# A change to a kernel

A Trainium2 kernel in raw Bass. Each change is traced through the code before it is run; then its result is given, and at the end why.

## The inputs

The reference program's inputs, by name, type and shape:

~~~text
x: float32 [2048, 256]
adj: float32 [2048, 2048]
L0_gnn_weight: float32 [256, 256]
L0_gnn_bias: float32 [256]
L0_gnn_node_w: float32 [256, 1]
L0_gnn_edge_w: float32 [256, 256]
L0_ffn_gate_w: float32 [4, 256]
L0_ffn_thr_w: float32 [1, 256]
L0_ffn_fc1_w: float32 [4, 256, 256]
L0_ffn_lora_A: float32 [4, 256, 16]
L0_ffn_lora_B: float32 [4, 16, 256]
L0_ffn_fc2_w: float32 [4, 256, 256]
L1_gnn_Wks: float32 [8, 256, 64]
L1_gnn_Wqs: float32 [8, 256, 64]
L1_gnn_Wvs: float32 [8, 256, 64]
L1_gnn_Wo: float32 [8, 64, 256]
L1_ffn_expert_weights: float32 [8, 256, 256]
L1_ffn_expert_biases: float32 [8, 256]
L1_ffn_mixer_w: float32 [8, 256]
L1_ffn_mixer_b: float32 [8]
~~~

## The kernel

This version passes the check below. Parts that the changes do not touch are left out, as marked.

~~~python
from contextlib import ExitStack, contextmanager
import numpy as np
import concourse.bass as bass
from concourse import mybir
F32 = mybir.dt.float32
F16 = mybir.dt.float16
BF16 = mybir.dt.bfloat16
ALU = mybir.AluOpType
ACT = mybir.ActivationFunctionType
AX = mybir.AxisListType
RMAX = bass.bass_isa.ReduceOp.max
RADD = bass.bass_isa.ReduceOp.add
P = 128
STAGES = 4
class Tally:
    def __init__(self, eng, sem):
        self.eng, self.sem, self.n = eng, sem, 0
    def add(self, ins):
        ins.then_inc(self.sem, 1)
        self.n = self.n + 1
        return ins
    def wait(self):
        self.eng.wait_ge(self.sem, self.n)
    @contextmanager
    def loop(self, count, per):
        start = self.n
        with self.eng.Fori(0, count) as i:
            self.n = start + i * per
            yield i
        self.n = start + count * per
def product_pair(value):
    a = np.arange(1024, 2048, dtype=np.float64) / 1024
    b = (value / a).astype(np.float16).astype(np.float64)
    n = int(np.argmin(np.abs(a * b - value)))
    return float(a[n]), float(b[n])
def gnn_moe_program(nc, x, adj, w_gnn0, g_bias, w_ffn0, lora_a, lora_bt, fc2, w_gnn1, wo, w_ffn1, expert_biases, mixer_b, out):
# ... lines 37 to 42 stand in the diff
    TPC = C // P
    E, _, R = lora_a.shape
    ER = E * R
    HD = 64
    H = wo.shape[0] // HD
    NE = expert_biases.shape[0]
    EPS = 1e-5
    WS = 64.0
# ... lines 51 to 53 left out
    with ExitStack() as ctx:
        def sem(name):
            return ctx.enter_context(nc.semaphore(name))
        def sems(name, n):
            return [sem(f"{name}{i}") for i in range(n)]
        def sb(name, shape, dt=F32):
            return ctx.enter_context(nc.sbuf_tensor(name, shape, dt))
        X = sb("X", [P, NT, D])
        MASK = sb("MASK", [P, NT, N], BF16)
        arena = sb("arena", [P, 121 * 256])
        def area(kib, words, dt=F32):
            a = arena[:, int(kib * 256):int(kib * 256) + words]
            return a if dt == F32 else a.bitcast(dt)
        def xt_area(kib):
            return area(kib, KD * N, F16).rearrange("p (h k n) -> p h k n", h=2, k=KD)
        xt_low = xt_area(0)
        XT = [(xt_low[:, 0], xt_low[:, 1])] * 3 + [(xt_area(81)[:, 0], xt_area(81)[:, 1])]
        def weights(kib_stage, kib_parts, cols):
            stage = area(kib_stage, KD * cols).rearrange("p (k n) -> p k n", k=KD)
# ... lines 73 to 79 stand in the diff
        SUP = area(32, NT * D).rearrange("p (t n) -> p t n", t=NT)
        PROB = [area(48 + 8 * s, N) for s in range(2)]
        PROBT = [area(64 + 8 * s, N) for s in range(2)]
        ADJ = [area(80 + 8 * s, N) for s in range(2)]
        MROW = [area(96 + 4 * s, N // 2, BF16) for s in range(2)]
# ... lines 85 to 96 stand in the diff
        PF = [area(113 + 2 * s, C) for s in range(4)]
        PH = [area(s, C // 2, F16) for s in range(4)]
        PL = [area(4 + s, C // 2, F16) for s in range(4)]
        MJUNK = [area(12 + b, C // 2, BF16) for b in range(2)]
        ATS = [area(0 + 2 * s, C) for s in range(2)]
        ATTT = [area(4 + 2 * s, C) for s in range(2)]
# ... lines 103 to 109 stand in the diff
        eye_a = sb("eye_a", [P, P], F16)
        eye_b = sb("eye_b", [P, P], F16)
        ones = sb("ones", [P, P], F16)
        gbias = area(114, D)
        mbias = sb("mbias", [P, NE])
        STATS = sb("STATS", [P, NT, 6])
        small = sb("small", [P, 6, NT])
        MEAN, VAR, RSTD, SD, TA, TB = (small[:, i, :] for i in range(6))
# ... lines 118 to 122 left out
        RSUM = sb("RSUM", [P, 2])
        RSC = sb("RSC", [P, 4])
        LG = sb("LG", [P, NT, 8])
        GW = sb("GW", [P, NT, 8])
        GS = sb("GS", [P, 4, NT])
# ... lines 128 to 136 stand in the diff
        PS = [ctx.enter_context(nc.psum_tensor(f"PS{b}", [P, C], F32)) for b in range(8)]
        dve_done = sem("dve_done")
        x_in, small_in = sem("x_in"), sem("small_in")
        w_in, w_high, w_low = sem("w_in"), sem("w_high"), sem("w_low")
        ident_zero, ident_ready, consts_ready = sem("ident_zero"), sem("ident_ready"), sem("consts_ready")
        var_ready, std_ready = sem("var_ready"), sem("std_ready")
        xn_ready, xn_transposed = sems("xn_ready", 2), sems("xn_transposed", 2)
        xh_ready, xl_ready = sems("xh_ready", 2), sems("xl_ready", 2)
        h_psum, hh_ready, hl_ready = sems("h_psum", 2), sems("hh_ready", 2), sems("hl_ready", 2)
        sup_psum, sup_copied, z_copied = sems("sup_psum", 2), sems("sup_copied", 2), sems("z_copied", 2)
        z_max, z_allmax, z_neg, z_exp, z_sum = (sem(f"z_{n}") for n in ("max", "allmax", "neg", "exp", "sum"))
        adj_in, mask_ready, mask_stored = sems("adj_in", 2), sems("mask_ready", 2), sems("mask_stored", 2)
        e_ready, e_read = sems("e_ready", NCH), sems("e_read", NCH)
        nmax_ready, p_ready = sems("nmax_ready", 2), sems("p_ready", 2)
        pt_psum, pt_ready = sems("pt_psum", 2), sems("pt_ready", 2)
        o_ready, o_read = sems("o_ready", 2), sems("o_read", 2)
        x_ready = sem("x_ready")
        bt_zero, f0_in = sem("bt_zero"), sem("f0_in")
# ... lines 155 to 161 stand in the diff
        stack_in, row_ones = sems("stack_in", 2), sem("row_ones")
        rmax_psum, rmax_read = sems("rmax_psum", 2), sems("rmax_read", 2)
        rmax_ready, rneg_ready, rrow_psum, rrow_ready = (sem(n) for n in ("rmax_ready", "rneg_ready", "rrow_psum", "rrow_ready"))
# ... lines 165 to 171 stand in the diff
        y_psum, y_read, y_tile = sem("y_psum"), sems("y_read", 4), sem("y_tile")
# ... lines 173 to 179 stand in the diff
        adj_tiles = adj.rearrange("(t p) n -> t p n", p=P)
        LAG = 3
        SHIFT = 7
# ... lines 183 to 188 left out
        def _(sp):
            def load_weights(layer, w):
                sp.dma_start(W[layer][0], w.rearrange("(k p) n -> p k n", p=P)).then_inc(w_in, 16)
# ... lines 192 to 195 left out
            with sp.Fori(0, HT) as it:
                for s in range(2):
                    sp.wait_ge(mask_ready[s], it + 1)
                    sp.dma_start(ADJ[s], adj_tiles[2 * it + s, :, :]).then_inc(adj_in[s], 16)
                for s in range(2):
                    sp.wait_ge(mask_ready[s], it + 2)
                    sp.dma_start(MASK[:, 2 * it + s, :], MROW[s]).then_inc(mask_stored[s], 16)
            def cut(n):
                if STAGES == n:
                    sp.wait_ge(x_ready, n)
# ... lines 206 to 225 stand in the diff
                    for part in range(2):
                        sp.dma_start(QK[q, part, bass.ds(2 * pair, 2), :, :].rearrange("h d n -> (h d) n"),
                                     QKS[q][part]).then_inc(qk_stored[q], 16)
            def load_stack(h, s):
                for tile, at, q, part in ((KS, 0, 1, 0), (KS, HD, 1, 1), (QD, 0, 0, 0), (QD, HD, 0, 0),
                                          (QL, 0, 0, 1), (KO, 0, 1, 0)):
                    sp.dma_start(tile[s][at:at + HD, :], QK[q, part, h, :, :]).then_inc(stack_in[s], 16)
# ... lines 233 to 236 left out
            with sp.Fori(1, H // 2) as pair:
                for s in range(2):
                    sp.wait_ge(st_ready[3], 32 * pair + 16 * s - 16)
                    load_stack(2 * pair + s, s)
            sp.dma_start(WO, wo.rearrange("(k p) n -> p k n", p=P)).then_inc(wo_in, 16)
# ... lines 242 to 247 stand in the diff
            with sp.Fori(0, NT) as t:
                sp.wait_ge(y_tile, t + 1)
                sp.dma_start(out_tiles[:, t, :], X[:, t, :]).then_inc(stored, 16)
            sp.wait_ge(stored, 16 * NT)
        @block.gpsimd
        def _(pool):
# ... lines 254 to 260 left out
            def node_max():
                pool.wait_ge(z_max, 1)
                nc.gpsimd.partition_all_reduce(zs[:, 1:2], zs[:, 0:1], P, RMAX).then_inc(z_allmax, 1)
                pool.wait_ge(z_exp, 1)
                nc.gpsimd.partition_all_reduce(zs[:, 4:5], zs[:, 3:4], P, RADD).then_inc(z_sum, 1)
            node_max()
            if STAGES < 2:
# ... lines 268 to 275 stand in the diff
            nc.gpsimd.memset(V[:, :, :, HD:HD + 1], 1.0).then_inc(v_ones, 1)
            pool.wait_ge(v_ones, 1)
            for q in range(2):
                pool.wait_ge(qk_stored[q], 32 * H // 2 + 1)
            for n, (rows, value) in enumerate(((KO[0][HD:P, :], 0.0), (QL[0][HD:P, :], 0.0), (KO[1][HD:P, :], 0.0),
                                               (QL[1][HD:P, :], 0.0), (KO[0][HD:HD + 1, :], 1.0), (KO[1][HD:HD + 1, :], 1.0))):
# ... lines 282 to 309 stand in the diff
                return
            pool.wait_ge(x_ready, 3)
            nc.gpsimd.memset(BB, 0.0).then_inc(eb_zero, 1)
        @block.tensor
        def _(pe):
            def split_product(ps, left, right, last_of=None):
                n = 0
                for k in range(KD):
                    for a, b in ((0, 0), (0, 1), (1, 0)):
                        n += 1
                        last = pe.matmul(ps, left(a, k), right(b, k), start=(n == 1), stop=(n == 3 * KD),
# ... lines 321 to 335 stand in the diff
            pe.wait_ge(consts_ready, 1)
            transpose_nodes(0)
            xt, w = XT[0], W[0][1:]
            with pe.Fori(0, NCH) as c:
                for o in range(KD):
# ... lines 341 to 353 left out
            def edge_output(it, s):
                t = 2 * it + s
                def transposes(g):
                    pe.wait_ge(pt_ready[g % 2], 2 * t + g // 2 + 1)
                    for q in range(TPC):
                        j = g * TPC + q
                        last = pe.transpose(PS[4 + g % 2][:, q * P:(q + 1) * P], PROB[s][:, j * P:(j + 1) * P], identf[:, :])
                    last.then_inc(pt_psum[g % 2], 1)
                def products(g):
                    pe.wait_ge(pt_ready[g % 2], 2 * t + g // 2 + 2)
                    for q in range(TPC):
                        j = g * TPC + q
                        last = pe.matmul(PS[6 + s][:, 0:D], PROBT[s][:, j * P:(j + 1) * P], SUP[:, j, :],
# ... lines 367 to 386 left out
            edge_output(HT - 1, 0)
            edge_output(HT - 1, 1)
            if STAGES < 2:
                return
            pe.wait_ge(x_ready, 1)
# ... lines 392 to 428 stand in the diff
            transpose_nodes(2)
            xt, w = XT[2], W[2][1:]
            with pe.Fori(0, H // 2) as pair:
                for q in range(2):
                    pe.wait_ge(qk_low[q], NCH * pair + 1)
# ... lines 434 to 451 left out
            def max_row(n, parity, more=True):
                pe.wait_ge(rneg_ready, n + 1)
                pe.wait_ge(rmax_read[0], 8 * (n + 1) + (2 if more else 1))
                for r in range(TPC):
                    last = pe.matmul(PS[MAX_BANKS[0]][HD:HD + 1, r * P:(r + 1) * P], MNEG[:, parity, r:r + 1], identf[:, :],
                                     start=True, stop=True, skip_group_check=True)
                last.then_inc(rrow_psum, 1)
            def scores(u, s, ic, j):
# ... lines 460 to 463 left out
                ps, cols, keys = PS[ST_BANKS[b]], slice(ic * C, (ic + 1) * C), slice(j * P, (j + 1) * P)
# ... lines 465 to 469 left out
                for q in range(TPC):
                    last = pe.matmul(ps[:, q * P:(q + 1) * P], MASK[:, ic * TPC + q, keys], identb[:, :],
                                     start=False, stop=(q == TPC - 1), skip_group_check=True)
                last.then_inc(st_ready[b], 1)
            def products(head, u, j):
                pe.wait_ge(pl_ready[j % 4], u * 4 + j // 4 + 1)
                for q in range(TPC):
                    if j == 0 and q % 2 == 0:
                        pe.wait_ge(att_read[q // 2], u + 1)
                    o, at, rows = PS[O_BANKS[q // 2]], (q % 2) * VW, slice(q * P, (q + 1) * P)
                    pe.matmul(o[:, at:at + VW], PH[j % 4][:, rows], V[:, j, head, :], start=(j == 0 and q % 2 == 0),
                              stop=False, skip_group_check=True)
                    last = pe.matmul(o[:, at:at + HD + 1], PL[j % 4][:, rows], V[:, j, head, 0:HD + 1], start=False,
# ... lines 483 to 511 left out
            with pe.Fori(0, H // 2 - 1) as pair:
                for s in range(2):
                    head = 2 * pair + s
# ... lines 515 to 517 left out
            for s in range(2):
                head = H - 2 + s
# ... lines 520 to 526 left out
            with pe.Fori(0, HT) as it:
                for s in range(2):
                    pe.wait_ge(att_copied[s], it + 1)
                    pe.wait_ge(at_ready[s], it + 1)
                    for k in range(KC):
                        last = pe.transpose(PS[s][:, k * P:(k + 1) * P], ATS[s][:, k * P:(k + 1) * P], identf[:, :])
                    last.then_inc(at_psum[s], 1)
                for s in range(2):
                    pe.wait_ge(at_ready[s], it + 2)
                    pe.wait_ge(wo_read[s], it + 1)
                    for k in range(KC):
                        last = pe.matmul(PS[2 + s][:, 0:D], ATTT[s][:, k * P:(k + 1) * P], WO[:, k, :],
                                         start=(k == 0), stop=(k == KC - 1))
                    last.then_inc(wo_psum[s], 1)
            if STAGES < 4:
                return
            pe.wait_ge(x_ready, 3)
# ... lines 544 to 552 stand in the diff
                for e in range(NE // 2):
                    pe.wait_ge(y_read[e], t + 1)
                    pe.matmul(PS[e][:, :], ones[:, :], BB[:, e * C:(e + 1) * C], start=True, stop=False,
                              skip_group_check=True)
                    n = 0
                    for k in range(KD):
                        for a, b in ((0, 0), (0, 1), (1, 0)):
                            n += 1
                            last = pe.matmul(PS[e][:, :], xt[a][:, k, bass.ds(t * P, P)], w[b][:, k, e * C:(e + 1) * C],
                                             start=False, stop=(n == 3 * KD), skip_group_check=True)
                    last.then_inc(y_psum, 1)
        @block.scalar
        def _(act):
            def high_weights(layer):
                act.wait_ge(w_in, 16 * (layer + 1))
                act.activation(W[layer][1], W[layer][0], ACT.Copy, scale=WS).then_inc(w_high, 1)
# ... lines 569 to 580 stand in the diff
                    act.wait_ge(h_psum[o], c + 1)
                    act.activation(HTh[:, o, bass.ds(c * C, C)], PS[2 + o][:, :], ACT.Copy, scale=1 / WS).then_inc(hh_ready[o], 1)
            with act.Fori(0, HT) as it:
                for s in range(2):
                    act.wait_ge(sup_psum[s], it + 1)
                    act.activation(SUP[:, 2 * it + s, :], PS[4 + s][:, 0:D], ACT.Copy, scale=1 / WS).then_inc(sup_copied[s], 1)
# ... lines 587 to 603 left out
            act.activation(NATT[:, :], ZC[:, :], ACT.Exp, bias=zs[:, 2:3], accum_out=zs[:, 3:4]).then_inc(z_exp, 1)
            with act.Fori(0, HT - 1) as it:
                for s in range(2):
# ... lines 607 to 635 stand in the diff
                    act.wait_ge(qk_stored[q], 32 * pair + 1)
                    for c in range(NCH):
                        act.wait_ge(qk_psum, 2 * NCH * pair + NCH * q + c + 1)
                        act.activation(QKS[q][0][:, c * C:(c + 1) * C], PS[4 * q + c][:, :], ACT.Copy,
                                       scale=1 / WS).then_inc(qk_high, 1)
# ... lines 641 to 667 left out
            for s in range(2):
                for ic in range(NCH):
                    row = (H - 2 + s) * NCH + ic + 3
                    exps(H - 2 + s, s, ic, row if row < H * NCH else None)
            with act.Fori(0, HT) as it:
                for s in range(2):
                    act.wait_ge(at_psum[s], it + 2)
                    act.wait_ge(wo_psum[s], it + 1)
# ... lines 676 to 682 stand in the diff
            act.activation(BB[0:1, :], BSTAGE[0:1, :], ACT.Copy, scale=WS).then_inc(eb_high, 1)
            act.wait_ge(sh_ready, 2)
            act.activation(GW[:, :, 0:NE], LG[:, :, 0:NE], ACT.Exp).then_inc(ex_ready, 1)
        @block.vector
        def _(dve):
            own = Tally(dve, dve_done)
            def take_waits(n):
                dve.memset(idle_cells[:, n:n + 1], 0.0)
            tt, ts, stt = dve.tensor_tensor, dve.tensor_scalar, dve.scalar_tensor_tensor
            def low_weights(layer):
# ... lines 693 to 701 stand in the diff
                own.add(tt(TA, me, mo, ALU.subtract))
                own.add(tt(TB, ve, vo, ALU.add))
                own.wait()
                own.add(ts(MEAN, MEAN, 0.5, None, ALU.mult))
# ... lines 706 to 714 left out
                own.add(tt(TA, TA, VAR, ALU.mult))
                own.wait()
                own.add(ts(TA, TA, -0.5, 1.5, ALU.mult, ALU.add))
# ... lines 718 to 741 stand in the diff
                    cols = bass.ds(c * C, C)
                    dve.wait_ge(hh_ready[o], c + 1)
                    stt(out=HTl[:, o, cols], in0=PS[2 + o][:, :], scalar=1 / WS, in1=HTh[:, o, cols], op0=ALU.mult,
                        op1=ALU.subtract).then_inc(hl_ready[o], 1)
# ... lines 746 to 762 left out
            def edge_max(it, s, t):
# ... lines 764 to 775 left out
                ts(NMX[:, s:s + 1], RSC[:, 2:3], -1.0, None, ALU.mult).then_inc(nmax_ready[s], 1)
            def edge_update(it, s, t):
                dve.wait_ge(o_ready[s], it + 2)
                own.add(dve.reciprocal(RSC[:, 0:1], RSUM[:, s:s + 1]))
                own.wait()
                own.add(tt(RSC[:, 1:2], RSC[:, 0:1], NATT[:, bass.ds(t, 1)], ALU.mult))
# ... lines 782 to 793 stand in the diff
            for s in range(2):
                dve.wait_ge(o_read[s], HT + 1)
            for s in range(2):
                dve.wait_ge(mask_stored[s], 16 * HT + 1)
            with dve.Fori(0, NT) as t:
                last = tt(MASK[:, t, bass.ds(t * P, P)], MASK[:, t, bass.ds(t * P, P)], not_eye[:, :], ALU.mult)
                last.then_inc(dve_done, 1)
            own.n = own.n + NT
            own.wait()
# ... lines 803 to 810 stand in the diff
                cols = n + (n == E)
                own.add(ts(LG[:, :, 0:cols], ps[:, 0:NT * cols].rearrange("p (t e) -> p t e", e=cols), 1 / WS, None, ALU.mult))
                own.wait()
                if bias is not None:
# ... lines 815 to 843 left out
            own.add(tt(GS[:, 0, :], GS[:, 0, :], GS[:, 1, :], ALU.add))
            own.wait()
            own.add(dve.reciprocal(GS[:, 1, :], GS[:, 0, :]))
# ... lines 847 to 874 stand in the diff
                    dve.wait_ge(qk_stored[q], 32 * pair + 1)
                    for c in range(NCH):
                        b = 4 * q + c
                        dve.wait_ge(qk_high, 2 * NCH * pair + NCH * q + c + 1)
                        stt(out=QKS[q][1][:, c * C:(c + 1) * C], in0=PS[b][:, :], scalar=1 / WS, in1=QKS[q][0][:, c * C:(c + 1) * C],
                            op0=ALU.mult, op1=ALU.subtract).then_inc(qk_low[q], 1)
# ... lines 881 to 893 left out
            def row_negate(n, parity):
# ... lines 895 to 898 left out
                dve.tensor_reduce(MR[:, :], MQ[:, :, :], AX.X, ALU.max).then_inc(rmax_ready, 1)
                dve.wait_ge(rmax_ready, n + 1)
                ts(MNEG[:, parity, :], MR[:, :], -1.0, None, ALU.mult).then_inc(rneg_ready, 1)
# ... lines 902 to 918 stand in the diff
                    row_negate(g, g % 2)
# ... lines 920 to 936 stand in the diff
                        attend(2 * pair + s, ic, s or ic, True, s == 1 and ic == NCH - 1)
# ... lines 938 to 954 stand in the diff
            own.add(ts(BSTAGE[32:33, :], BSTAGE[0:1, :], WS, None, ALU.mult))
            own.add(dve.tensor_copy(BSTAGE[64:65, :], BB[0:1, :]))
            own.wait()
            own.add(tt(BB[32:33, :], BSTAGE[32:33, :], BSTAGE[64:65, :], ALU.subtract))
# ... lines 959 to 1010 left out
~~~

## The check

Each version is built for the chip and then run in the instruction-level simulator with its race detector on. The run must end, and the outputs must be finite and agree with the reference within bounds. A version can fail by a data race, a semaphore race, a deadlock, NaN or inf, wrong values, a read of memory that it has not written, or a refusal by the build. The simulator fills memory that was never written with NaN and refuses most reads of bytes that still belong to an earlier tile.

## Change 1, to the kernel above

~~~diff
--- before.py
+++ after.py
@@ -37,6 +37,7 @@
     N, D = x.shape
     NT = N // P
     HT = NT // 2
+    QT = NT // 4
     KD = D // P
     C = 512
     NCH = N // C
@@ -73,7 +74,7 @@
             parts = area(kib_parts, KD * cols, F16).rearrange("p (h k n) -> p h k n", h=2, k=KD)
             return stage, parts[:, 0], parts[:, 1]
         W_COLS = [D + D + 1, E * D + E + 1, 3 * H * HD, NE * D + NE]
-        W_AT = [(104, 109), (48, 57), (61, 49), (16, 33)]
+        W_AT = [(104, 109), (104, 112.25), (83, 49), (16, 33)]
         W = [weights(*W_AT[i], W_COLS[i]) for i in range(4)]
         ht = area(16, KD * N, F16).rearrange("p (h k n) -> p h k n", h=2, k=KD)
         HTh, HTl = ht[:, 0], ht[:, 1]
@@ -85,12 +86,13 @@
         HID = area(16, E * KD * C).rearrange("p (o n) -> p o n", o=E * KD)
         FC2 = area(66, E * KD * D).rearrange("p (o n) -> p o n", o=E * KD)
         BT = area(74, E * KD * ER).rearrange("p (o n) -> p o n", o=E * KD)
-        LA = area(76, E * KD * R).rearrange("p (o n) -> p o n", o=E * KD)
-        MM = area(77, D)
-        LOW = [area(78 + s / 2, P) for s in range(2)]
-        LOWT = [area(79 + s / 2, P) for s in range(2)]
+        LA = area(76, E * KD * ER).rearrange("p (o n) -> p o n", o=E * KD)
+        MM = area(78, D)
+        LOWT = area(79, C)
+        GX = area(32, NT * P).rearrange("p (t n) -> p t n", t=NT)
+        GT = area(40, N)
         VW = 2 * HD + 1
-        V = area(16, NT * H * VW // 2, F16).rearrange("p (t h d) -> p t h d", t=NT, h=H)
+        V = area(16.25, NT * H * VW // 2, F16).rearrange("p (t h d) -> p t h d", t=NT, h=H)
         QKS = [[area(90 + 8 * s + 4 * q, N // 2, F16) for q in range(2)] for s in range(2)]
         ATT = area(49, NT * H * HD).rearrange("p (t n) -> p t n", t=NT)
         KS, QD, QL, KO = ([area(81 + 16 * s + 4 * q, N // 2, F16) for s in range(2)] for q in range(4))
@@ -103,7 +105,7 @@
         WO = area(8, H * HD // P * D).rearrange("p (k n) -> p k n", k=H * HD // P)
         BB = area(50, NE * D // 2, F16)
         BSTAGE = area(54, NE * D)
-        XN = [sb(f"XN{s}", [P, D]) for s in range(2)]
+        XN = [area(62 + 2 * s, 2 * D).rearrange("p (t d) -> p t d", t=2) for s in range(2)]
         identf = sb("identf", [P, P])
         identb = sb("identb", [P, P], BF16)
         not_eye = sb("not_eye", [P, P], BF16)
@@ -128,9 +130,8 @@
         MQ = sb("MQ", [P, TPC, NCH])
         MR = sb("MR", [P, TPC])
         MNEG = sb("MNEG", [P, 2, TPC])
-        RD = sb("RD", [P, 2, 2])
-        OH = area(14, 4 * HD).rearrange("p (b n) -> p b n", b=2)
-        OL = area(15, 4 * HD).rearrange("p (b n) -> p b n", b=2)
+        RD = sb("RD", [P, TPC])
+        OC = area(14, TPC * VW).rearrange("p (q d) -> p q d", q=TPC)
         idle_cells = sb("idle_cells", [P, NT])
         ST_BANKS, O_BANKS, MAX_BANKS = (0, 1, 4, 7), (2, 3), (5, 6)
         QK = nc.dram_tensor("qk_scratch", [2, 2, H, HD, N], F16).ap()
@@ -155,7 +156,8 @@
         lg_ready, sh_ready, ex_ready = sem("lg_ready"), sem("sh_ready"), sem("ex_ready")
         m_product, m_copied = sem("m_product"), sem("m_copied")
         hid_psum, hid_ready = sems("hid_psum", 4), sems("hid_ready", 4)
-        low_psum, low_ready, lowt_psum, lowt_ready = (sems(n, 2) for n in ("low_psum", "low_ready", "lowt_psum", "lowt_ready"))
+        low_psum, low_ready = sem("low_psum"), sem("low_ready")
+        gx_ready, gt_psum, gt_ready = sem("gx_ready"), sems("gt_psum", 2), sem("gt_ready")
         f0_psum, f0_read = sems("f0_psum", 2), sems("f0_read", 2)
         v_ones, v_psum, v_read = sem("v_ones"), sems("v_psum", 2), sems("v_read", 2)
         qk_psum, qk_high, qk_low, qk_stored = sem("qk_psum"), sem("qk_high"), sems("qk_low", 2), sems("qk_stored", 2)
@@ -165,7 +167,7 @@
         st_ready, exp_done, pv_done = sems("st_ready", 4), sems("exp_done", 4), sems("pv_done", 4)
         pl_ready, att_ready = sems("pl_ready", 4), sem("att_ready")
         v_high = sems("v_high", 2)
-        rden_ready, att_read = sem("rden_ready"), sems("att_read", 2)
+        rden_ready, att_read, halves_added = sem("rden_ready"), sems("att_read", 2), sem("halves_added")
         wo_in, att_copied, at_psum, at_ready = sem("wo_in"), sems("att_copied", 2), sems("at_psum", 2), sems("at_ready", 2)
         wo_psum, wo_read = sems("wo_psum", 2), sems("wo_read", 2)
         eb_in, eb_zero, eb_high, eb_low = sem("eb_in"), sem("eb_zero"), sem("eb_high"), sem("eb_low")
@@ -173,7 +175,7 @@
         stored = sem("stored")
         start_at_one = [*mask_ready, *xn_transposed, *xl_ready, *hl_ready, *z_copied, *e_read, *pt_ready, *o_read, *o_ready,
                         *mask_stored, *nmax_ready, *hid_ready, *f0_read, *qk_low, *qk_stored, *v_read, *rmax_read, *exp_done,
-                        *att_read, att_ready, *pv_done, *at_psum, *at_ready, *wo_read, *wo_psum, *y_read, *lowt_psum]
+                        *att_read, att_ready, *pv_done, *at_psum, *at_ready, *wo_read, *wo_psum, *y_read, low_ready]
         block = ctx.enter_context(nc.Block())
         x_tiles = x.rearrange("(t p) d -> p t d", p=P)
         out_tiles = out.rearrange("(t p) d -> p t d", p=P)
@@ -206,20 +208,21 @@
                     sp.dma_start(out_tiles, X[:, :, :]).then_inc(stored, 16)
                     sp.wait_ge(stored, 16)
                 return STAGES == n
+            sp.wait_ge(z_max, 1)
+            load_weights(1, w_ffn0)
             if cut(1):
                 return
             sp.wait_ge(x_ready, 1)
-            load_weights(1, w_ffn0)
             sp.dma_start(FC2, fc2.rearrange("e (k p) d -> p (e k) d", p=P)).then_inc(f0_in, 16)
-            sp.dma_start(LA, lora_a.rearrange("e (k p) r -> p (e k) r", p=P)).then_inc(f0_in, 16)
-            sp.wait_ge(bt_zero, 1)
+            sp.wait_ge(bt_zero, 2)
             for e in range(E):
+                sp.dma_start(LA[:, e * KD:(e + 1) * KD, e * R:(e + 1) * R],
+                             lora_a[e].rearrange("(k p) r -> p k r", p=P)).then_inc(f0_in, 16)
                 sp.dma_start(BT[:, e * KD:(e + 1) * KD, e * R:(e + 1) * R],
                              lora_bt[e].rearrange("(k p) r -> p k r", p=P)).then_inc(f0_in, 16)
+            load_weights(2, w_gnn1)
             if cut(2):
                 return
-            sp.wait_ge(x_ready, 2)
-            load_weights(2, w_gnn1)
             with sp.Fori(0, H // 2) as pair:
                 for q in range(2):
                     sp.wait_ge(qk_low[q], NCH * pair + NCH + 1)
@@ -242,6 +245,7 @@
             if cut(3):
                 return
             sp.wait_ge(pv_done[3], 16 * H + 1)
+            sp.wait_ge(att_ready, NCH * H + 1)
             load_weights(3, w_ffn1)
             sp.wait_ge(x_ready, 3)
             sp.dma_start(BSTAGE[0:1, :], expert_biases.rearrange("k d -> (k d)").rearrange("(a n) -> a n", a=1)).then_inc(eb_in, 16)
@@ -268,8 +272,9 @@
                 return
             pool.wait_ge(x_ready, 1)
             nc.gpsimd.memset(BT, 0.0).then_inc(bt_zero, 1)
-            for s in range(2):
-                nc.gpsimd.memset(LOW[s], 0.0).then_inc(bt_zero, 1)
+            nc.gpsimd.memset(LA, 0.0).then_inc(bt_zero, 1)
+            for padded in (GX, MM, LOWT):
+                nc.gpsimd.memset(padded, 0.0).then_inc(bt_zero, 1)
             if STAGES < 3:
                 return
             pool.wait_ge(x_ready, 2)
@@ -282,28 +287,28 @@
                 if n:
                     pool.wait_ge(row_ones, n)
                 nc.gpsimd.memset(rows, value).then_inc(row_ones, 1)
-            def low_probs(head, ic):
+            def low_probs(head, ic, before):
                 u = head * NCH + ic
-                for j in range(3, NT, 4):
-                    pool.wait_ge(exp_done[3], u * 4 + j // 4 + 2)
-                    nc.gpsimd.tensor_tensor(PL[3], PF[3], PH[3], ALU.subtract).then_inc(pl_ready[3], 1)
-            def join_halves(head, ic):
-                u = head * NCH + ic
-                for b in range(2):
-                    pool.wait_ge(att_read[b], u + 2)
-                    tiles = ATT[:, ic * TPC + 2 * b:ic * TPC + 2 * b + 2, bass.ds(head * HD, HD)]
-                    nc.gpsimd.tensor_tensor(tiles, OH[:, b, :].rearrange("p (q d) -> p q d", q=2),
-                                            OL[:, b, :].rearrange("p (q d) -> p q d", q=2), ALU.add).then_inc(att_ready, 1)
+                for j in range(1, NT, 2):
+                    b = j % 4
+                    pool.wait_ge(exp_done[b], u * 4 + j // 4 + 2)
+                    nc.gpsimd.tensor_tensor(PL[b], PF[b], PH[b], ALU.subtract).then_inc(pl_ready[b], 1)
+                    if j == 5 and before:
+                        join_halves(u - 1, head - (ic == 0), (ic - 1) % NCH)
+            def join_halves(u, head, ic):
+                pool.wait_ge(rden_ready, u + 1)
+                nc.gpsimd.tensor_tensor(OC[:, :, 0:HD], OC[:, :, 0:HD], OC[:, :, HD + 1:VW], ALU.add).then_inc(halves_added, 1)
+                pool.wait_ge(halves_added, u + 1)
+                nc.gpsimd.tensor_tensor(ATT[:, ic * TPC:(ic + 1) * TPC, bass.ds(head * HD, HD)], OC[:, :, 0:HD],
+                                        RD[:, :].unsqueeze(2).to_broadcast([P, TPC, HD]), ALU.mult).then_inc(att_ready, 1)
             with pool.Fori(0, H // 2) as pair:
                 for s in range(2):
                     for ic in range(NCH):
-                        if s or ic:
-                            join_halves(2 * pair + s - (ic == 0), (ic - 1) % NCH)
-                        low_probs(2 * pair + s, ic)
-                join_halves(2 * pair + 1, NCH - 1)
+                        low_probs(2 * pair + s, ic, s or ic)
+                join_halves(NCH * (2 * pair + 2) - 1, 2 * pair + 1, NCH - 1)
             with pool.Fori(0, HT) as it:
                 for s in range(2):
-                    pool.wait_ge(att_ready, 2 * NCH * H + 1)
+                    pool.wait_ge(att_ready, NCH * H + 1)
                     pool.wait_ge(at_psum[s], it + 1)
                     nc.gpsimd.tensor_copy(ATS[s], ATT[:, 2 * it + s, :]).then_inc(att_copied[s], 1)
             if STAGES < 4:
@@ -321,15 +326,17 @@
                                          skip_group_check=True)
                 return last
             def transpose_nodes(f):
-                with pe.Fori(0, HT) as it:
+                with pe.Fori(0, QT) as it:
                     for s in range(2):
-                        pe.wait_ge(xn_ready[s], f * HT + it + 1)
-                        pe.wait_ge(xl_ready[s], f * HT + it + 1)
+                        pe.wait_ge(xn_ready[s], f * QT + it + 1)
+                        pe.wait_ge(xl_ready[s], f * QT + it + 1)
                         for k in range(KD):
-                            last = pe.transpose(PS[s][:, k * P:(k + 1) * P], XN[s][:, k * P:(k + 1) * P], identf[:, :])
+                            for r in range(2):
+                                at = (2 * k + r) * P
+                                last = pe.transpose(PS[s][:, at:at + P], XN[s][:, r, k * P:(k + 1) * P], identf[:, :])
                         last.then_inc(xn_transposed[s], 1)
                 for s in range(2):
-                    pe.wait_ge(xl_ready[s], (f + 1) * HT + 1)
+                    pe.wait_ge(xl_ready[s], (f + 1) * QT + 1)
                 pe.wait_ge(w_low, f + 1)
                 pe.wait_ge(w_high, f + 1)
             pe.wait_ge(ident_ready, 2)
@@ -392,37 +399,62 @@
             transpose_nodes(1)
             xt, w = XT[1], W[1][1:]
             GC = E * D
-            with pe.Fori(0, NT) as t:
-                split_product(PS[2][:, bass.ds(t * (E + 1), E + 1)], lambda a, k: xt[a][:, k, bass.ds(t * P, P)],
-                              lambda b, k: w[b][:, k, GC:GC + E + 1]).then_inc(lg_ready, 1)
-            pe.wait_ge(f0_in, 16 * (2 + E))
+            with pe.Fori(0, QT) as it:
+                for r in range(4):
+                    t = 4 * it + r
+                    split_product(PS[2][:, bass.ds(t * (E + 1), E + 1)], lambda a, k: xt[a][:, k, bass.ds(t * P, P)],
+                                  lambda b, k: w[b][:, k, GC:GC + E + 1]).then_inc(lg_ready, 1)
+            pe.wait_ge(f0_in, 16 * (1 + 2 * E))
             for o in range(E * KD):
                 last = pe.matmul(PS[3][0:ER, 0:D], BT[:, o, :], FC2[:, o, :], start=(o == 0), stop=(o == E * KD - 1))
             last.then_inc(m_product, 1)
             pe.wait_ge(m_copied, 1)
-            with pe.Fori(0, NCH) as c:
+            LOW_LAG = 2
+            def hidden(c, o):
+                b = o % 4
+                pe.wait_ge(hid_ready[b], 2 * c + o // 4 + 1)
+                split_product(PS[4 + b][:, :], lambda a, k: w[a][:, k, o * P:(o + 1) * P],
+                              lambda bb, k: xt[bb][:, k, bass.ds(c * C, C)]).then_inc(hid_psum[b], 1)
+            def adapter(c, o):
+                pe.wait_ge(hid_ready[o % 4], 2 * c + o // 4 + 2)
+                if o == 0:
+                    pe.wait_ge(low_ready, c + 1)
+                last = pe.matmul(PS[0][0:ER, :], LA[:, o, :], HID[:, o, :], start=(o == 0), stop=(o == E * KD - 1))
+                if o == E * KD - 1:
+                    last.then_inc(low_psum, 1)
+            def expert_outputs(c):
+                pe.wait_ge(low_ready, c + 2)
+                for s in range(2):
+                    pe.wait_ge(f0_read[s], c + 1)
+                    for r in range(2):
+                        n = 2 * s + r
+                        last = pe.matmul(PS[2 + s][:, r * D:(r + 1) * D], LOWT[:, n * P:(n + 1) * P], MM, start=True, stop=True)
+                    last.then_inc(f0_psum[s], 1)
+            def gates_transposed():
+                pe.wait_ge(gx_ready, 1)
+                for g in range(NCH):
+                    if g >= 2:
+                        pe.wait_ge(gt_ready, g - 1)
+                    for q in range(TPC):
+                        last = pe.transpose(PS[1 + g % 2][:, q * P:(q + 1) * P], GX[:, g * TPC + q, :], identf[:, :])
+                    last.then_inc(gt_psum[g % 2], 1)
+            def expert_chunk(c, before):
                 for o in range(E * KD):
-                    b = o % 4
-                    pe.wait_ge(hid_ready[b], 2 * c + o // 4 + 1)
-                    split_product(PS[4 + b][:, :], lambda a, k: w[a][:, k, o * P:(o + 1) * P],
-                                  lambda bb, k: xt[bb][:, k, bass.ds(c * C, C)]).then_inc(hid_psum[b], 1)
-                for b in range(4):
-                    pe.wait_ge(hid_ready[b], 2 * c + 3)
-                for u in range(TPC // 2):
-                    for s in range(2):
-                        n = 2 * u + s
-                        pe.wait_ge(f0_read[s], 2 * c + u + 1)
-                        for e in range(E):
-                            for k in range(KD):
-                                last = pe.matmul(PS[s][:, e * R:(e + 1) * R], HID[:, e * KD + k, n * P:(n + 1) * P],
-                                                 LA[:, e * KD + k, :], start=(k == 0), stop=(k == KD - 1))
-                        last.then_inc(low_psum[s], 1)
-                    for s in range(2):
-                        pe.wait_ge(low_ready[s], 2 * c + u + 1)
-                        pe.transpose(PS[2 + s][:, 0:P], LOW[s], identf[:, :]).then_inc(lowt_psum[s], 1)
-                    for s in range(2):
-                        pe.wait_ge(lowt_ready[s], 2 * c + u + 1)
-                        pe.matmul(PS[s][:, 0:D], LOWT[s][0:ER, :], MM[0:ER, :], start=True, stop=True).then_inc(f0_psum[s], 1)
+                    hidden(c, o)
+                    if o >= LOW_LAG:
+                        adapter(c, o - LOW_LAG)
+                    elif before is not None:
+                        adapter(before, E * KD + o - LOW_LAG)
+                    if o == 4 and before is not None:
+                        expert_outputs(before)
+            expert_chunk(0, None)
+            gates_transposed()
+            pe.wait_ge(gt_ready, NCH)
+            with pe.Fori(1, NCH) as c:
+                expert_chunk(c, c - 1)
+            for o in range(E * KD - LOW_LAG, E * KD):
+                adapter(NCH - 1, o)
+            expert_outputs(NCH - 1)
             if STAGES < 3:
                 return
             pe.wait_ge(x_ready, 2)
@@ -544,9 +576,11 @@
             transpose_nodes(3)
             xt, w = XT[3], W[3][1:]
             GC = NE * D
-            with pe.Fori(0, NT) as t:
-                split_product(PS[4][:, bass.ds(t * NE, NE)], lambda a, k: xt[a][:, k, bass.ds(t * P, P)],
-                              lambda b, k: w[b][:, k, GC:GC + NE]).then_inc(lg_ready, 1)
+            with pe.Fori(0, QT) as it:
+                for r in range(4):
+                    t = 4 * it + r
+                    split_product(PS[4][:, bass.ds(t * NE, NE)], lambda a, k: xt[a][:, k, bass.ds(t * P, P)],
+                                  lambda b, k: w[b][:, k, GC:GC + NE]).then_inc(lg_ready, 1)
             pe.wait_ge(eb_high, 1)
             pe.wait_ge(eb_low, 1)
             with pe.Fori(0, NT) as t:
@@ -569,12 +603,13 @@
             def transposed_nodes(f):
                 act.wait_ge(var_ready, f + 1)
                 act.activation(SD, VAR, ACT.Sqrt).then_inc(std_ready, 1)
-                with act.Fori(0, HT) as it:
+                if f in (0, 3):
+                    high_weights(f)
+                with act.Fori(0, QT) as it:
                     for s in range(2):
-                        act.wait_ge(xn_transposed[s], f * HT + it + 2)
-                        act.activation(XT[f][0][:, :, bass.ds((2 * it + s) * P, P)],
-                                       PS[s][:, 0:KD * P].rearrange("p (k n) -> p k n", k=KD), ACT.Copy).then_inc(xh_ready[s], 1)
-            high_weights(0)
+                        act.wait_ge(xn_transposed[s], f * QT + it + 2)
+                        act.activation(XT[f][0][:, :, bass.ds((2 * it + s) * 2 * P, 2 * P)],
+                                       PS[s][:, :].rearrange("p (k n) -> p k n", k=KD), ACT.Copy).then_inc(xh_ready[s], 1)
             transposed_nodes(0)
             with act.Fori(0, NCH) as c:
                 for o in range(KD):
@@ -607,29 +642,32 @@
                     edge_exp(it, s)
                     edge_evacuate(it, s)
                     mask_row(it + 1, s)
+            high_weights(1)
             for s in range(2):
                 edge_exp(HT - 1, s)
                 edge_evacuate(HT - 1, s)
             if STAGES < 2:
                 return
-            high_weights(1)
             transposed_nodes(1)
+            high_weights(2)
             act.wait_ge(sh_ready, 1)
             act.activation(GW[:, :, 0:E], LG[:, :, 0:E], ACT.Exp).then_inc(ex_ready, 1)
             act.activation(GS[:, 3, :], LG[:, :, E], ACT.Exp, scale=-1.0).then_inc(ex_ready, 1)
             act.wait_ge(m_product, 1)
+            act.wait_ge(bt_zero, 5)
             act.activation(MM[0:ER, :], PS[3][0:ER, 0:D], ACT.Copy).then_inc(m_copied, 1)
-            with act.Fori(0, NCH) as c:
-                for o in range(0, E * KD, 2):
+            def hidden_relu(c):
+                for o in range(E * KD):
                     act.wait_ge(hid_psum[o % 4], 2 * c + o // 4 + 1)
                     act.activation(HID[:, o, :], PS[4 + o % 4][:, :], ACT.Relu, scale=1 / WS).then_inc(hid_ready[o % 4], 1)
-                for u in range(TPC // 2):
-                    for s in range(2):
-                        act.wait_ge(lowt_psum[s], 2 * c + u + 2)
-                        act.activation(LOWT[s][0:ER, :], PS[2 + s][0:ER, 0:P], ACT.Copy).then_inc(lowt_ready[s], 1)
+            hidden_relu(0)
+            for g in range(NCH):
+                act.wait_ge(gt_psum[g % 2], g // 2 + 1)
+                act.activation(GT[:, g * C:(g + 1) * C], PS[1 + g % 2][:, :], ACT.Copy).then_inc(gt_ready, 1)
+            with act.Fori(1, NCH) as c:
+                hidden_relu(c)
             if STAGES < 3:
                 return
-            high_weights(2)
             transposed_nodes(2)
             with act.Fori(0, H // 2) as pair:
                 for q in range(2):
@@ -676,7 +714,6 @@
                     act.activation(ATTT[s], PS[s][:, :], ACT.Copy).then_inc(at_ready[s], 1)
             if STAGES < 4:
                 return
-            high_weights(3)
             transposed_nodes(3)
             act.wait_ge(eb_in, 16)
             act.wait_ge(eb_zero, 1)
@@ -693,9 +730,9 @@
                 dve.wait_ge(w_high, layer + 1)
                 stt(out=W[layer][2], in0=W[layer][0], scalar=WS, in1=W[layer][1], op0=ALU.mult,
                     op1=ALU.subtract).then_inc(w_low, 1)
+            def stats(t):
+                own.add(dve.bn_stats(STATS[:, t, :], X[:, t, :]))
             def layernorm(f):
-                with own.loop(NT, 1) as t:
-                    own.add(dve.bn_stats(STATS[:, t, :], X[:, t, :]))
                 own.wait()
                 me, ve, mo, vo = (STATS[:, :, i] for i in (1, 2, 4, 5))
                 own.add(tt(MEAN, me, mo, ALU.add))
@@ -718,24 +755,36 @@
                 own.wait()
                 own.add(tt(RSTD, RSTD, TA, ALU.mult))
                 own.wait()
-                with dve.Fori(0, HT) as it:
+                def normalised(it, s):
+                    dve.wait_ge(xn_transposed[s], f * QT + it + 1)
+                    for r in range(2):
+                        t = 4 * it + 2 * s + r
+                        last = ts(XN[s][:, r, :], X[:, t, :], MEAN[:, bass.ds(t, 1)], RSTD[:, bass.ds(t, 1)], ALU.subtract, ALU.mult)
+                    last.then_inc(xn_ready[s], 1)
+                def low_part(it, s):
+                    cols = bass.ds((2 * it + s) * 2 * P, 2 * P)
+                    dve.wait_ge(xh_ready[s], f * QT + it + 1)
+                    tt(XT[f][1][:, :, cols], PS[s][:, :].rearrange("p (k n) -> p k n", k=KD), XT[f][0][:, :, cols],
+                       ALU.subtract).then_inc(xl_ready[s], 1)
+                for s in range(2):
+                    normalised(0, s)
+                if f in (0, 3):
+                    low_weights(f)
+                with dve.Fori(0, QT - 1) as it:
                     for s in range(2):
-                        t = 2 * it + s
-                        dve.wait_ge(xn_transposed[s], f * HT + it + 1)
-                        ts(XN[s][:, :], X[:, t, :], MEAN[:, bass.ds(t, 1)], RSTD[:, bass.ds(t, 1)], ALU.subtract,
-                           ALU.mult).then_inc(xn_ready[s], 1)
-                    for s in range(2):
-                        cols = bass.ds((2 * it + s) * P, P)
-                        dve.wait_ge(xh_ready[s], f * HT + it + 1)
-                        tt(XT[f][1][:, :, cols], PS[s][:, 0:KD * P].rearrange("p (k n) -> p k n", k=KD), XT[f][0][:, :, cols],
-                           ALU.subtract).then_inc(xl_ready[s], 1)
+                        low_part(it, s)
+                        normalised(it + 1, s)
+                for s in range(2):
+                    low_part(QT - 1, s)
             dve.wait_ge(ident_ready, 2)
             own.add(dve.tensor_copy(identb[:, :], identf[:, :]))
             own.add(ts(not_eye[:, :], identf[:, :], -1.0, 1.0, ALU.mult, ALU.add))
             own.add(ts(eye_a[:, :], identf[:, :], EYE_A, None, ALU.mult))
             ts(eye_b[:, :], identf[:, :], EYE_B, None, ALU.mult).then_inc(consts_ready, 1)
             dve.wait_ge(x_in, 16)
-            low_weights(0)
+            with own.loop(QT, 4) as it:
+                for r in range(4):
+                    stats(4 * it + r)
             layernorm(0)
             with dve.Fori(0, NCH) as c:
                 for o in range(KD):
@@ -782,12 +831,15 @@
                 own.wait()
                 stt(out=X[:, t, :], in0=PS[6 + s][:, 0:D], scalar=RSC[:, 1:2], in1=X[:, t, :], op0=ALU.mult,
                     op1=ALU.add).then_inc(o_read[s], 1)
+                dve.wait_ge(o_read[s], it + 2)
+                stats(t)
             edge_max(0, 0, 0)
-            with own.loop(HT - 1, 6) as it:
+            with own.loop(HT - 1, 8) as it:
                 edge_max(it, 1, 2 * it + 1)
                 edge_update(it, 0, 2 * it)
                 edge_max(it + 1, 0, 2 * it + 2)
                 edge_update(it, 1, 2 * it + 1)
+            low_weights(1)
             edge_max(HT - 1, 1, NT - 1)
             edge_update(HT - 1, 0, NT - 2)
             edge_update(HT - 1, 1, NT - 1)
@@ -803,8 +855,8 @@
             dve.nop().then_inc(x_ready, 1)
             if STAGES < 2:
                 return
-            low_weights(1)
             layernorm(1)
+            low_weights(2)
             dve.wait_ge(lg_ready, NT)
             def softmax_shift(n, bias):
                 lg, ps = LG[:, :, 0:n], PS[2 if n == E else 4]
@@ -847,28 +899,26 @@
             own.wait()
             own.add(tt(GW[:, :, 0:E], GW[:, :, 0:E], GS[:, 1, :].unsqueeze(2).to_broadcast([P, NT, E]), ALU.mult))
             own.wait()
-            dve.wait_ge(bt_zero, 3)
-            with dve.Fori(0, NCH) as c:
-                for o in range(1, E * KD, 2):
-                    dve.wait_ge(hid_psum[o % 4], 2 * c + o // 4 + 1)
-                    ts(HID[:, o, :], PS[4 + o % 4][:, :], 1 / WS, 0.0, ALU.mult, ALU.max).then_inc(hid_ready[o % 4], 1)
-                for u in range(TPC // 2):
-                    for s in range(2):
-                        t = c * TPC + 2 * u + s
-                        dve.wait_ge(low_psum[s], 2 * c + u + 1)
-                        dve.wait_ge(lowt_psum[s], 2 * c + u + 1)
-                        tt(LOW[s][:, 0:ER].rearrange("p (e r) -> p e r", e=E), PS[s][:, 0:ER].rearrange("p (e r) -> p e r", e=E),
-                           GW[:, t, 0:E].unsqueeze(2).to_broadcast([P, E, R]), ALU.mult).then_inc(low_ready[s], 1)
-                    for s in range(2):
-                        t = c * TPC + 2 * u + s
-                        dve.wait_ge(f0_psum[s], 2 * c + u + 1)
-                        tt(X[:, t, :], PS[s][:, 0:D], X[:, t, :], ALU.add).then_inc(f0_read[s], 1)
-            for s in range(2):
-                dve.wait_ge(f0_read[s], HT + 1)
+            dve.wait_ge(bt_zero, 5)
+            ts(GX[:, :, 0:ER].rearrange("p t (e r) -> p t e r", e=E), GW[:, :, 0:E].unsqueeze(3).to_broadcast([P, NT, E, R]),
+               1.0, None, ALU.mult).then_inc(gx_ready, 1)
+            dve.wait_ge(gt_ready, NCH)
+            with own.loop(NCH, TPC) as c:
+                dve.wait_ge(low_psum, c + 1)
+                tt(LOWT[0:ER, :], PS[0][0:ER, :], GT[0:ER, bass.ds(c * C, C)], ALU.mult).then_inc(low_ready, 1)
+                for s in range(2):
+                    dve.wait_ge(f0_psum[s], c + 1)
+                    pair = X[:, bass.ds(c * TPC + 2 * s, 2), :]
+                    tt(pair, PS[2 + s][:, :].rearrange("p (t d) -> p t d", t=2), pair, ALU.add).then_inc(f0_read[s], 1)
+                for s in range(2):
+                    dve.wait_ge(f0_read[s], c + 2)
+                    for r in range(2):
+                        stats(c * TPC + 2 * s + r)
+            for s in range(2):
+                dve.wait_ge(f0_read[s], NCH + 1)
             dve.nop().then_inc(x_ready, 1)
             if STAGES < 3:
                 return
-            low_weights(2)
             layernorm(2)
             with dve.Fori(0, H // 2) as pair:
                 for q in range(2):
@@ -902,17 +952,15 @@
             def low_probs(u, j):
                 dve.wait_ge(exp_done[j % 4], u * 4 + j // 4 + 2)
                 tt(PL[j % 4], PF[j % 4], PH[j % 4], ALU.subtract).then_inc(pl_ready[j % 4], 1)
-            def normalise(u):
+            def take_outputs(u):
+                dve.wait_ge(pv_done[3], u * 4 + 5)
+                dve.wait_ge(att_ready, u + 1)
                 for b in range(2):
-                    if b == 0:
-                        dve.wait_ge(pv_done[3], u * 4 + 5)
-                        dve.wait_ge(att_ready, 2 * u + 1)
-                    o = PS[O_BANKS[b]][:, 0:2 * VW].rearrange("p (q d) -> p q d", q=2)
-                    dve.reciprocal(RD[:, b, :], o[:, :, HD]).then_inc(rden_ready, 1)
-                    dve.wait_ge(rden_ready, 2 * u + b + 1)
-                    rd = RD[:, b, :].unsqueeze(2).to_broadcast([P, 2, HD])
-                    tt(OH[:, b, :].rearrange("p (q d) -> p q d", q=2), o[:, :, 0:HD], rd, ALU.mult)
-                    tt(OL[:, b, :].rearrange("p (q d) -> p q d", q=2), o[:, :, HD + 1:VW], rd, ALU.mult).then_inc(att_read[b], 1)
+                    dve.tensor_copy(OC[:, 2 * b:2 * b + 2, :], PS[O_BANKS[b]][:, 0:2 * VW].rearrange("p (q d) -> p q d", q=2)
+                                    ).then_inc(att_read[b], 1)
+                for b in range(2):
+                    dve.wait_ge(att_read[b], u + 2)
+                dve.reciprocal(RD[:, :], OC[:, :, HD]).then_inc(rden_ready, 1)
             for g in range(NCH):
                 row_max(g, g, range(NT if g < NCH - 1 else NT - SHIFT))
                 if g < NCH - 1:
@@ -920,17 +968,17 @@
             def attend(head, ic, before, ahead, last):
                 u = head * NCH + ic
                 for j in range(NT):
-                    if j == LAG and before:
-                        normalise(u - 1)
-                    if j % 4 < 3:
-                        low_probs(u, j)
+                    if j == LAG - 1 and before:
+                        take_outputs(u - 1)
                     n, next_head, g, q = maxima_piece(ic, j)
                     if ahead or not next_head:
                         row_max(u + n, g, (q,))
                         if q == NT - 1:
                             row_negate(u + n, (ic + 3) % 2)
+                    if j % 2 == 0:
+                        low_probs(u, j)
                 if last:
-                    normalise(u)
+                    take_outputs(u)
             with dve.Fori(0, H // 2 - 1) as pair:
                 for s in range(2):
                     for ic in range(NCH):
@@ -938,17 +986,18 @@
             for s in range(2):
                 for ic in range(NCH):
                     attend(H - 2 + s, ic, s or ic, s == 0, s == 1 and ic == NCH - 1)
-            with dve.Fori(0, HT) as it:
+            with own.loop(HT, 2) as it:
                 for s in range(2):
                     t = 2 * it + s
                     dve.wait_ge(wo_psum[s], it + 2)
                     tt(X[:, t, :], PS[2 + s][:, 0:D], X[:, t, :], ALU.add).then_inc(wo_read[s], 1)
+                    dve.wait_ge(wo_read[s], it + 2)
+                    stats(t)
             for s in range(2):
                 dve.wait_ge(wo_read[s], HT + 1)
             dve.nop().then_inc(x_ready, 1)
             if STAGES < 4:
                 return
-            low_weights(3)
             layernorm(3)
             dve.wait_ge(eb_high, 1)
             dve.wait_ge(eb_zero, 1)
~~~

### Trace

1. Hunks in diff order.
- `QT = NT // 4`.
- W[1] moves to 104/112.25, W[2] to 83/49.
- LA grows to E*KD*ER. MM goes to 78 and LOWT to 79 (C words). New GX is at 32 and GT at 40; V starts at 16.25.
- XN moves into the arena at 62 and 64.
- OC at 14 replaces OH/OL; RD becomes [P,TPC].
- Semaphores: single low_psum/low_ready, new gx_ready, gt_psum, gt_ready, halves_added; the start list is edited.
- SP: weight loads move earlier, LA loads go per expert, W[3] also waits for att_ready.
- Pool: memsets, odd low_probs, new join_halves.
- PE: two tiles per transpose bank, logits by fours, new expert pipeline.
- ACT: weight conversion moved, all Relu, GT copies.
- DVE: stats moved into updates, pipelined layernorm, GX, LOWT, take_outputs, even low_probs.

2. Shapes: PROB at 8 KiB fixes N=2048, so NT=16, NCH=4, QT=4. The areas fit D=256, KD=2, E=4, R=16, ER=64, H=8, NE=8. W[1] stage holds 2*1029*4 = 8232 B, bytes 106496 to 114728. Its parts start at 114944 and end at 123176; the arena ends at 123904. LA 76..78, MM 78..79, LOWT 79..81, GX 32..40, GT 40..48, HID 16..32. V is 33024 B, 16.25..48.5, below W[2] parts at 49..61. OC is 2064 B, 14..16.016, below V. All fit.

3. Can W[1]'s early DMA hit live data? It covers W[0] stage and parts. SP issues it after the adjacency loop, whose last `mask_ready` count of 9 comes from ACT `mask_row(7, s)`, after ACT evacuated every support product. PE's W[0] reads precede those. MROW ends at 104. The stage stops before gbias at 114.

4. ACT's `high_weights(1)` covers 114..115. Is gbias still needed? It follows the edge loop, hence the nmax increments of DVE's earlier work. The line that reads gbias is left out. The visible `edge_update` does not use it, and after the mask multiplication comes `x_ready` directly. Nothing printed shows a late reader.

5. Deadlock around `w_in` 32? ACT waits after its loop; SP needs only mask_row(7), issued in trip 6. DVE `low_weights(1)` waits for w_high 2, while ACT's `edge_exp(7,0)` needs edge_max(7,0), already done in DVE trip 6. No cycle.

6. XN at 62..66 shares bytes with PROB[1] and PROBT[0] in layer 0. PE transposes read XN before supports exist, and DVE fills PROB only with the maxima. Layer 1 writes XN after all o_read and x_ready. In layer 2 W[2] parts end at 61 and ATT is written only after QK. In layer 3 BB is 50..54 and BSTAGE 54..62. Disjoint or ordered.

7. transpose_nodes: PE writes at `(2 * k + r) * P`, filling 512 columns. ACT views them as k by 256 and stores at (2it+s)*256, where token tile 4it+2s+r belongs. For f=1, it=0: xn_transposed waits for 5, equal to start 1 plus 4. ACT waits for 6, PE for xl_ready 5, and afterwards for 9. The last DVE trip, it=2, normalises it=3 after count f*4+4, which PE's it=2 transposes supply. Balanced.

8. Tally: `edge_update` adds reciprocal, product and now one stats. Two updates plus the old remainder give 6+2=8. Other loops declare 4 (QT), 4 (TPC) and 2 (HT), matching their stats calls. Each stats waits for its X write: o_read it+2, f0_read c+2, wo_read it+2, all starting at one. STATS is therefore complete when layernorm executes `own.wait()`.

9. W[2] early: SP loads 83..95 after x_ready 1, when ADJ is dead. The parts overlap PROB, dead too. w_in 32 stays unambiguous because x_ready 1 follows w_high 2. QKS overwrites the stage only after w_low 3 let PE proceed. KO/QL memsets wait for qk_stored 129.

10. Expert inputs: bt_zero runs BT, LA, GX, MM, LOWT = 5. SP waits for 2, ACT and DVE for 5. f0_in totals 1+8 DMAs, equal to `16 * (1 + 2 * E)`. Rows 64..127 of MM and LOWT are zeroed, and so are GX columns 64..127; the 128-row reads meet written bytes. GX's write has three free dims on DVE in SBUF; the Trainium skill's 4-D operand layout holds that.

11. Hidden pipeline: c=0 does hidden 0..7 and adapters 0..5. Gates use banks 1 and 2; logits in bank 2 were read before gx_ready. g=2 waits for gt_ready 1, g=3 for 2. Then c=1: adapters 6 and 7 of chunk 0 raise low_psum to 1; DVE, past gt_ready 4, writes LOWT and low_ready becomes 2. adapter(1,0) waits for 2 and expert_outputs(0) for 2. At c=3 low_ready reaches 4, then the tail makes it 5, as `c + 2` asks. Balanced.

12. Is HID[:,6] overwritten before adapter(0,6) reads it? ACT writes it after hid_psum of hidden(1,6), issued after adapter(0,6). The Trainium skill's TensorE page says matmuls complete in program order, so the increment covers the read. LOWT reuse waits for both f0_psum values. Bank 0 reuse waits for low_ready.

13. expert_outputs puts two start/stop products in one bank at different columns. The skill's PSUM page says a start clears bits, not data, and neither half accumulates later. Bank 3's old product was copied before m_copied.

14. Attention: even j on DVE, odd on Pool, so each pl_ready[b] has one incrementing engine. take_outputs(u-1) at j=2 waits for products(u-1,15). With LAG 3 these belong to PE step 2. Could PE need the maximum that DVE has not yet read? DVE pieces 9 and 10 are read at j=0 and 1; piece 11 reuses piece 9's bank. The PE loop itself is left out, so only this much follows; no cycle shows.

15. OC/RD: DVE waits for att_ready u+1, copies, then `reciprocal` after both att_read u+2. Pool waits for rden_ready u+1, adds, waits for halves_added u+1, multiplies. For u=0: 1, 1, then att_ready 2. For u=31: att_ready 33, the count used by SP and ATS. SP's new wait guards OC's last 16 bytes against W[3] at 16. Pool touches only SBUF.

16. Pool at j=5 waits for rden_ready u, supplied at DVE j=2, which needs no Pool work from the current unit. Pair ends call `take_outputs(u)` and the matching join, with `before` false at the next start.

17. The riskiest new accesses are OC reuse, closed by `dve.wait_ge(att_ready, u + 1)`, and the PE step order behind the earlier take_outputs, partly unseen. Every traced count balances and no overlap is live, so the forecast is that the version passes.

Verdict before the run: it passes the check (chance of passing: 77 in 100).

### Result

The version passed the check.

## Why change 1 passed

A near version failed with a data race:

~~~text
RaceCondition: Single-core race (core 0)
WRITE(arena) without proper synchronization with prior op WRITE(arena) which is Pool instruction #15, but this WRITE is only synchronized with Pool instructions through #13.
Prior Instruction I-194 :  PL Memset out=[dt.float32@arena_set+19968:[[30976, 128], [1, 256]]] mode=Const constant=0  update:S[bt_zero]++1
Current Instruction I-1375 : ACT Activation wait:S[m_product]>=1 out=[dt.float32@arena_set+19968:[[30976, 64], [1, 256]]] in=[dt.float32@PS3_set:[[512, 64], [1, 256]], 0, 1, 0] func=ActivationFunctionType.Copy  update:S[m_copied]++1
~~~

From that version to this one:

~~~diff
--- before.py
+++ after.py
@@ -12,5 +12,5 @@
 RADD = bass.bass_isa.ReduceOp.add
 P = 128
-STAGES = 2
+STAGES = 4
 class Tally:
     def __init__(self, eng, sem):
@@ -655,4 +655,5 @@
             act.activation(GS[:, 3, :], LG[:, :, E], ACT.Exp, scale=-1.0).then_inc(ex_ready, 1)
             act.wait_ge(m_product, 1)
+            act.wait_ge(bt_zero, 5)
             act.activation(MM[0:ER, :], PS[3][0:ER, 0:D], ACT.Copy).then_inc(m_copied, 1)
             def hidden_relu(c):
~~~

The near version broke at `MM`. The change adds a third Pool writer group, `for padded in (GX, MM, LOWT)`, because `expert_outputs` now reads all 128 rows of `MM` and `LOWT`. ACT then writes `MM[0:ER, :]` over the zeros, so zeroing must come first. The memsets raise `bt_zero` in the order BT 1, LA 2, GX 3, MM 4, LOWT 5. ACT's `act.wait_ge(bt_zero, 5)` therefore covers the MM memset.

The near version lacks that line (it also has `STAGES = 2`). Its message names a Pool memset at word 19968, which is 78 × 256, the start of `MM`, 128 partitions by 256. The other write is the ACT copy of 64 partitions, waiting only for `m_product`.

That wait orders Pool work only through #13, while the memset is #15. This fits the code: SP's `sp.wait_ge(bt_zero, 2)` leads through `f0_in` and PE's `m_product`, and covers LA but not GX or MM. In the kernel before the change, Pool never wrote `MM` in this phase and only `MM[0:ER, :]` was read, so no such wait was needed.

The rule comes from the message: two writes of the same bytes on different engines need a synchronising chain.

The trace in hindsight. The forecast was right. Step 10 decided it: it counts five memsets and records that ACT waits for 5. It never puts the question of the memset against ACT's copy into `MM`, so the closing line is noted without its purpose.
Step 3, "It covers W[0] stage and parts": the load ends at byte 114728, while the W[0] parts end at 115720.
Step 5, "SP needs only mask_row(7)": SP also waits at the added `sp.wait_ge(z_max, 1)`.
Step 4 (last reader of gbias) and step 14 (PE step order, pieces 9 to 11) rested on left-out lines. The pass settles both doubts for the simulator; the chip was not run.

To carry over. When a change adds a zeroing memset on one engine to a buffer that another engine partly fills, check that the filling write waits, directly or through a chain, for that memset's own count or a later one; a chain through an earlier count of the same semaphore leaves the later memsets unordered.
